# A change to a kernel

A Trainium2 kernel in raw Bass. Each change is traced through the code before it is run; then its result is given, and at the end why.

## The inputs

From the reference program:

~~~python
kernel_name = 'mk_decoder_preln_d1_seqx_r2_c53a22'
~~~

The reference program's inputs, by name, type and shape:

~~~text
x: float32 [8, 224, 512]
ctx_1024: float32 [8, 750, 512]
mask_BxS2_bk0: bool [8, 750]
L0_attn_qkv_w: float32 [768, 512]
L0_attn_qkv_alpha: float32 [768, 1]
L0_attn_bias_q: float32 [1, 16, 1, 1]
L0_attn_bias_k: float32 [1, 16, 1, 1]
L0_attn_q_alpha: float32 [1, 16, 1, 1]
L0_attn_q_zp: float32 [1, 16, 1, 1]
L0_attn_k_alpha: float32 [1, 16, 1, 1]
L0_attn_k_zp: float32 [1, 16, 1, 1]
L0_attn_v_alpha: float32 [1, 16, 1, 1]
L0_attn_v_zp: float32 [1, 16, 1, 1]
L0_attn_attn_alpha: float32 [1, 16, 1, 1]
L0_attn_attn_zp: float32 [1, 16, 1, 1]
L0_attn_proj_w: float32 [512, 256]
L0_attn_proj_b: float32 [512]
L0_attn_proj_alpha: float32 [512, 1]
L0_xattn_Wq: float32 [512, 32]
L0_xattn_bq: float32 [32]
L0_xattn_Wk: float32 [512, 32]
L0_xattn_bk: float32 [32]
L0_xattn_Wv: float32 [512, 32]
L0_xattn_bv: float32 [32]
L0_xattn_Wout: float32 [512, 512]
L0_xattn_bout: float32 [512]
L0_ffn_gamma: float32 [512]
L0_ffn_beta: float32 [512]
L0_ffn_Wr: float32 [512, 8]
L0_ffn_br: float32 [8]
L0_ffn_W1: float32 [8, 512, 2048]
L0_ffn_b1: float32 [8, 2048]
L0_ffn_W2: float32 [8, 2048, 512]
L0_ffn_b2: float32 [8, 512]
~~~

## The kernel

This version passes the check below. Parts that the changes do not touch are left out, as marked.

~~~python
from contextlib import ExitStack
import concourse.bass as bass
from concourse import mybir
F32 = mybir.dt.float32
F16 = mybir.dt.float16
BF16 = mybir.dt.bfloat16
I32 = mybir.dt.int32
U32 = mybir.dt.uint32
U8 = mybir.dt.uint8
ALU = mybir.AluOpType
ACT = mybir.ActivationFunctionType
AX = mybir.AxisListType
# ... lines 13 to 18 left out
class Uses:
# ... lines 20 to 25 left out
    def before(self, name, n):
        return n * self.per_batch[self.bank[name]] + self.nth[name]
    def upto(self, name, n):
        return n * self.per_batch[self.bank[name]] + self.nth[name] + 1
def decoder_layer(nc, A, out, scr):
    BATCH, SEQ, DIM = A["x"].shape
# ... lines 32 to 37 left out
    TILES = BATCH * 2
# ... lines 39 to 42 left out
    KC = 6
# ... lines 44 to 47 left out
    assert PT == 112 and KT == 125 and DIM == 512 and HD == 16 and XD == 32 and EXPERTS == 8
    SLOT = 128
    PICKS = 2 * BATCH * SEQ
# ... lines 51 to 53 left out
    CAP = BATCH * SLICE
    CAP_TILES = CAP // SLOT
    assert SLICE > SEQ and CAP % SLOT == 0
    FC = FF // 128
    PIECE = C4 * 128 + DIM
    RING = 4
    NSTAGE = 2
    EACH = 2
# ... lines 62 to 77 stand in the diff
        if q < ATT:
            order.append((("s", q), q % SRING))
        if 3 <= q < ATT + 3:
            order.append((("pt", q - 3), 2 + (q - 3) % 2))
        if q in (4, 12):
            order.append((("o", q // 8), 4))
        if q in (13, 21):
            order.append((("oT", q // 8 - 1), 3))
# ... lines 86 to 91 left out
    U = Uses(order)
    with ExitStack() as ctx:
        def sb(name, shape, dt):
            return ctx.enter_context(nc.sbuf_tensor(name, shape, dt))
        def sem(name):
            return ctx.enter_context(nc.semaphore(name))
        B = [ctx.enter_context(nc.psum_tensor(f"bank{i}", [128, 512], F32)) for i in range(8)]
        filled = [sem(f"filled{i}") for i in range(8)]
        drained = [sem(f"drained{i}") for i in range(8)]
# ... lines 101 to 144 left out
        mask8 = sb("mask8", [BATCH * KC, KT], U8)
        maskf = sb("maskf", [BATCH * KC, KT], F32)
        mbias = sb("mbias", [KT, BATCH * KC], F32)
# ... lines 148 to 153 left out
        class Region:
            def __init__(self, whole):
                self.whole, self.at = whole, 0
            def take(self, parts, n, dt=F32):
                words = n if dt in (F32, I32, U32) else (n + 1) // 2
                t = self.whole[0:parts, self.at:self.at + words]
                self.at += words
                assert self.at <= self.whole.shape[1], self.at
                return t if dt == F32 else t.bitcast(dt)
        lent = Region(w_exp[:, 1].rearrange("p a f n -> p (a f n)").bitcast(F32))
        ctx_in = lent.take(KT, KC * DIM).rearrange("p (k c) -> p k c", k=KC)
        ctxT = lent.take(128, C4 * CTX).rearrange("p (c k) -> p c k", c=C4)
        x_in = lent.take(PT, 2 * DIM).rearrange("p (j c) -> p j c", j=2)
        xn = lent.take(PT, 2 * DIM).rearrange("p (j c) -> p j c", j=2)
        xh = lent.take(128, C4 * SEQ, F16).rearrange("p (c t) -> p c t", c=C4)
        xl = lent.take(128, C4 * SEQ, F16).rearrange("p (c t) -> p c t", c=C4)
        kvT = lent.take(2 * XD, CTX)
        raw_at, q_at = lent.at, KC * DIM
        uq = lent.take(128, OC * SEQ).rearrange("p (o t) -> p o t", o=OC)
        Pb = lent.take(128, PRING * 2 * SEQ).rearrange("p (r h t) -> p r h t", r=PRING, h=2)
        Eb = lent.take(128, PRING * 2 * SEQ).rearrange("p (r h t) -> p r h t", r=PRING, h=2)
        x2n = lent.take(PT, 2 * DIM).rearrange("p (j c) -> p j c", j=2)
        x2T = lent.take(128, C4 * SEQ).rearrange("p (c t) -> p c t", c=C4)
        o32 = lent.take(PT, CH)
        oT = lent.take(128, CH // 128 * PT).rearrange("p (c t) -> p c t", c=CH // 128)
        work = sb("work", [128, WORK_WORDS], F32)
        own = Region(work[:, :])
# ... lines 181 to 186 left out
        late = Region(w_exp[:, 0, 0, EARLY:FC].rearrange("p f n -> p (f n)").bitcast(F32))
        E2 = late.take(128, KC * SEQ).rearrange("p (k t) -> p k t", k=KC)
        late = Region(w_exp[:, 0, 1, EARLY:FC].rearrange("p f n -> p (f n)").bitcast(F32))
# ... lines 190 to 193 left out
        qes, qos, kTs, vTs = [[tokens_last(r) for r in (own, late)] for _ in range(4)]
        vNs, vzs = [[tokens_first(r) for r in (own, late)] for _ in range(2)]
# ... lines 196 to 205 left out
        vr = own.take(PT, 2)
# ... lines 207 to 217 left out
        mx = own.take(PT, ATT * 2).rearrange("p (q h) -> p q h", h=2)
        nb = own.take(PT, ATT * 2).rearrange("p (q h) -> p q h", h=2)
        sums = own.take(PT, ATT * 2).rearrange("p (q h) -> p q h", h=2)
        ssa = own.take(PT, ATT * 2).rearrange("p (q h) -> p q h", h=2)
        ra = own.take(PT, ATT * 2).rearrange("p (q h) -> p q h", h=2)
# ... lines 223 to 231 left out
        prep = Region(lent.whole[:, raw_at:])
        qkv_raw = prep.take(128, OC * DIM).rearrange("p (t c) -> p t c", t=OC)
        wout_raw = prep.take(128, XREP * XD // 128 * DIM).rearrange("p (t c) -> p t c", t=DIM // 128)
        proj_raw = prep.take(128, DIM // 128 * CH).rearrange("p (t c) -> p t c", t=DIM // 128)
        prep2 = Region(lent.whole[:, q_at:q_at + C4 * CTX])
        qkv_int = prep2.take(128, OC * DIM, F16).rearrange("p (t c) -> p t c", t=OC)
        proj_int = prep2.take(128, DIM // 128 * CH).rearrange("p (t c) -> p t c", t=DIM // 128)
        ffn = Region(work[:, :])
        xg = ffn.take(128, 2 * DIM, F16)
        xgT = ffn.take(128, 8 * 128, F16).rearrange("p (c t) -> p c t", c=8)
        h32 = ffn.take(128, 2 * 512).rearrange("p (r n) -> p r n", r=2)
        hTh = ffn.take(128, FC * 128, F16).rearrange("p (f t) -> p f t", f=FC)
        hTl = ffn.take(128, FC * 128, F16).rearrange("p (f t) -> p f t", f=FC)
        ysb = ffn.take(128, DIM)
        more_stage = [ffn.take(128, PIECE) for _ in range(RING - NSTAGE)]
        allp = ffn.take(PT, TILES * 2 * EXPERTS).rearrange("p (t k e) -> p t k e", t=TILES, k=2)
        posy = ffn.take(PT, TILES * 2).rearrange("p (t k) -> p t k", t=TILES)
        total = ffn.take(PT, EXPERTS)
        tot_i = ffn.take(PT, EXPERTS, I32)
        tl = ffn.take(PT, EXPERTS)
        ends = [ffn.take(PT, EXPERTS) for _ in range(2)]
        base = ffn.take(PT, EXPERTS)
        shift = ffn.take(PT, EXPERTS)
        zsel = ffn.take(EXPERTS, EXPERTS)
        zsum = ffn.take(EXPERTS, 1)
        NTAB = FFN_TILES + 2
        tile_no = ffn.take(1, NTAB * EXPERTS).rearrange("p (t e) -> p t e", e=EXPERTS)
        past = ffn.take(1, NTAB * EXPERTS).rearrange("p (t e) -> p t e", e=EXPERTS)
        skip = ffn.take(1, EXPERTS)
        tile_f = ffn.take(1, NTAB)
        NOUT = 4
        fin = Region(work[:, :])
        y0 = fin.take(PT, NOUT * DIM).rearrange("p (r c) -> p r c", r=NOUT)
        y1 = fin.take(PT, NOUT * DIM).rearrange("p (r c) -> p r c", r=NOUT)
        rs = fin.take(PT, NOUT * DIM).rearrange("p (r c) -> p r c", r=NOUT)
        oo = fin.take(PT, NOUT * DIM).rearrange("p (r c) -> p r c", r=NOUT)
        crow = fin.take(2 * EXPERTS, DIM)
        coefT = stage[0:2 * EXPERTS].rearrange("p s n -> p (s n)")[:, 0:TILES * PT].rearrange("p (t n) -> p t n", t=TILES)
        coef = sb("coef", [PT, TILES, 2 * EXPERTS], F32)
        ssum = sb("ssum", [PT, TILES], F32)
        pos = sb("pos", [PT, TILES, 2], U32)
        posf = sb("posf", [PT, TILES, 2], F32)
        taken = sb("taken", [PT, EXPERTS], F32)
        first_place = sb("first_place", [PT, EXPERTS], F32)
        xg_tile = sb("xg_tile", [1, FFN_TILES + 2], I32)
        zero_at = sb("zero_at", [EXPERTS, 1], U32)
# ... lines 278 to 283 stand in the diff
        prep_p = sem("prep_p")
        ctx_loaded = sem("ctx_loaded")
        x_loaded = sem("x_loaded")
        stats = [sem(f"stats{k}") for k in range(4)]
        eps_added = [sem(f"eps_added{k}") for k in range(4)]
        rstd_ready = [sem(f"rstd_ready{k}") for k in range(4)]
        normed = [sem(f"normed{k}") for k in range(4)]
# ... lines 291 to 305 left out
        res_ready = sem("res_ready")
# ... lines 307 to 320 left out
        place_drained = sem("place_drained")
# ... lines 322 to 341 left out
        b2_loaded = sem("b2_loaded")
        coef_filled = sem("coef_filled")
        coefT_ready = sem("coefT_ready")
        res_loaded = [sem(f"res_loaded{r}") for r in range(NOUT)]
        y_gathered = [sem(f"y_gathered{r}") for r in range(NOUT)]
        c_filled = sem("c_filled")
        c_drained = sem("c_drained")
# ... lines 349 to 356 stand in the diff
        x_rows = A["x"].rearrange("b (j p) c -> p b j c", p=PT)
        ctx_rows = A["ctx"].rearrange("b (k p) c -> p b k c", p=KT)
        res_rows = scr["res"].rearrange("(b j p) c -> p b j c", p=PT, j=2)
        res_all = scr["res"].rearrange("(t p) c -> p t c", p=PT)
        out_all = out.rearrange("(t p) c -> p t c", p=PT)
        xg_slices = scr["xg"].rearrange("(e b h p) c -> p e (b h) c", e=EXPERTS, b=BATCH, h=2)
        xg_all = scr["xg"].rearrange("(t p) c -> p t c", p=SLOT)
# ... lines 364 to 379 left out
        def wait_apart(eng, *waits):
            waits = [(s, eng.to_reg(value)) for s, value in waits]
            eng.wait_ge(loaded, LOADED)
            for s, value in waits:
                eng.wait_ge(s, value)
# ... lines 385 to 406 left out
        ]
        for i, name in enumerate(("q_alpha", "q_zp", "k_alpha", "k_zp", "v_alpha", "v_zp", "bias_q", "bias_k")):
            loads.append((headp[:, i:i + 1], A[name].rearrange("a h b c -> h (a b c)")))
        for i, name in enumerate(("attn_alpha", "attn_zp", "v_alpha", "q_alpha", "k_alpha")):
            loads.append((rowp[:, i, :], over(A[name].rearrange(by_head), PT)))
        LOADED = 16 * len(loads)
        def splits(n):
# ... lines 414 to 449 stand in the diff
                with nc.allow_non_contiguous_dma(reason="small parameter vectors"):
                    sp.dma_start(dst, src).then_inc(loaded, 16)
            def load_x(n):
                sp.dma_start(x_in.unsqueeze(1), x_rows[:, bass.ds(n, 1)]).then_inc(x_loaded, 16)
            def load_ctx(n):
                sp.dma_start(ctx_in.unsqueeze(1), ctx_rows[:, bass.ds(n, 1)]).then_inc(ctx_loaded, 16)
            def load_residual(n):
                sp.dma_start(xpb.unsqueeze(1), x_rows[:, bass.ds(n, 1)]).then_inc(xr_loaded, 16)
            def store_batch(n, b):
                sp.wait_ge(res_ready, n + 1)
                sp.dma_start(res_rows[:, bass.ds(n, 1)], x1s[b].unsqueeze(1)).then_inc(res_stored, 16)
            def load_early(i):
                for k in range(EACH):
                    sp.wait_ge(split_done, i)
                    load_piece(sp, 0, i + k, k)
            def fill_zeros(n, b):
                if not (isinstance(n, int) and n == 0):
                    sp.wait_ge(scattered, 64 * (n - 1))
# ... lines 468 to 476 stand in the diff
                    load_ctx(n + 1)
# ... lines 478 to 485 stand in the diff
                    load_residual(n + 1)
            load_x(0)
            load_ctx(0)
            load_residual(0)
            sp.wait_ge(consts, CONSTS)
            sp.dma_start(y_all[:, FEWEST_TILES:], zeros16[:, :].bitcast(F32).unsqueeze(1).to_broadcast(
# ... lines 492 to 504 stand in the diff
                sp.wait_ge(split_done, EARLY)
                if f % RING >= NSTAGE:
                    sp.wait_ge(scattered, 64 * BATCH)
                load_piece(sp, 0, f, f % RING)
            sp.wait_ge(res_stored, 16 * BATCH)
            with sp.Fori(1, EXPERTS) as e:
                with sp.Fori(0, FC // RING) as i:
# ... lines 512 to 527 left out
        def _(pool):
# ... lines 529 to 565 left out
            def rstd_of(k, n):
                wait_apart(pool, (stats[k], n + 1))
                g.tensor_scalar(ve[:, k], mv[:, k, :, 1], EPS_LN, None, ALU.add).then_inc(eps_added[k], 1)
                pool.wait_ge(eps_added[k], n + 1)
                g.tensor_tensor(rstd[:, k], ve[:, k], powm[0:PT, :], ALU.pow).then_inc(rstd_ready[k], 1)
            def split_piece(w, e, f):
                k = f % RING
                before = EARLY // NSTAGE if k < NSTAGE else 0
                i = before + e * (FC // RING) + f // RING - EARLY // RING
# ... lines 575 to 578 left out
            def project(q, n, b):
                if q == LN_AT:
                    rstd_of(0, n)
            def context(q, n, b):
                pass
            def early(q, n, b):
# ... lines 585 to 589 left out
                if q in (15, 23):
# ... lines 591 to 593 left out
                    pool.wait_ge(drained[U.bank[u]], U.upto(u, n))
                    j = q // 8 - 1
                    g.tensor_tensor(x1s[b][:, j], x1s[b][:, j], xpb[:, j], ALU.add).then_inc(x1_ready, 1)
            def late(q, n, b):
                q -= 1
                if 0 <= q < ATT:
                    if q >= PRING:
                        u = ("pt", q - PRING)
                        pool.wait_ge(filled[U.bank[u]], U.upto(u, n))
                    wait_apart(pool, (ra_ready, n * ATT + q + 1))
                    for h in range(2):
                        H = 2 * (q % 8) + h
                        last = g.tensor_scalar(Pb[0:PT, q % PRING, h], Eb[0:PT, q % PRING, h],
                                               ra[:, q, h:h + 1], zH[:, H:H + 1], ALU.mult, ALU.add)
                    last.then_inc(affine_done, 1)
            def cross(q, n, b):
                if q == 0:
# ... lines 611 to 640 stand in the diff
            for i in range(EARLY, FC):
                split_piece(w_exp[:, 0], 0, i)
            def split_expert(e, place, first):
                if not first:
                    wait_apart(pool, (y_filled, first_tile(pool, e - 1)))
                for f in range(FC):
                    split_piece(w_exp[:, place], e, f)
            split_expert(1, 1, True)
            pool.wait_ge(routed, 1)
            with pool.Fori(1, EXPERTS // 2) as m:
                for place in range(2):
                    split_expert(2 * m + place, place, False)
# ... lines 653 to 665 left out
        def _(act):
# ... lines 667 to 669 left out
            def open_(u, n):
                act.wait_ge(filled[U.bank[u]], U.upto(u, n))
                return B[U.bank[u]]
            def copy_out(u, n, dst, src):
                act.wait_ge(filled[U.bank[u]], U.upto(u, n))
                s.activation(dst, src, ACT.Copy).then_inc(drained[U.bank[u]], 1)
            def project(q, n, b):
                if q in XT_AT:
                    j = XT_AT[q]
# ... lines 679 to 681 left out
                if q in QKV_AT:
                    p = QKV_AT[q]
# ... lines 684 to 687 left out
                    last.then_inc(drained[7], 1)
                if q == VN_AT:
                    copy_out("vN", n, vNs[b], B[7][0:PT, 0:CH].bitcast(F16).rearrange("p (j c) -> p j c", j=2))
            def context(q, n, b):
                if q in CTXT_AT and CTXT_AT[q] % 2 == 0:
                    k = CTXT_AT[q]
                    copy_out(("ctxT", k), n, ctxT[:, :, k * KT:(k + 1) * KT],
                             B[6][:, 0:4 * KT].rearrange("p (c t) -> p c t", c=C4))
                if q in KV_AT:
                    h = KV_AT[q]
                    bank = open_(("kv", h), n)
                    s.activation(kvT[:, h * CTX // 2:(h + 1) * CTX // 2], bank[0:2 * XD, 0:CTX // 2], ACT.Identity,
                                 bias=bkv[:, 0:1], accum_out=ksum[:, h:h + 1]).then_inc(drained[6], 1)
                if q == KVN_AT:
                    copy_out("kvN", n, kvN[:, :, 0:2 * XD], B[6][0:KT, 0:KC * 2 * XD].rearrange("p (k d) -> p k d", k=KC))
            def early(q, n, b):
                if 4 <= q < ATT + 4 and q % 2 == 0:
                    u = ("pt", q - 4)
                    if q - 4 >= PRING:
                        act.wait_ge(av_done, n * ATT + q - 4 - PRING + 1)
                    bank = open_(u, n)
                    s.activation(ptb[:, (q - 4) % PRING].rearrange("p k h t -> p (k h t)"), bank[0:PT, 0:4 * PT],
                                 ACT.Identity, bias=nmagic[0:PT, 0:1]).then_inc(drained[U.bank[u]], 1)
                if q in (14, 22):
                    copy_out(("oT", q // 8 - 1), n, oT, B[3][:, 0:2 * PT].rearrange("p (c t) -> p c t", c=2))
            def late(q, n, b):
                if q < ATT:
                    u = ("s", q)
                    act.wait_ge(nb_ready, n * ATT + q + 1)
                    if q >= PRING:
                        act.wait_ge(affine_done, n * ATT + q - PRING + 1)
# ... lines 719 to 724 left out
                    last.then_inc(drained[U.bank[u]], 1)
            def cross(q, n, b):
                if q in SPLIT_AT and splits(n):
                    k = SPLIT_AT[q]
                    act.wait_ge(piece_loaded[k], 32 * (n + 1))
                    s.activation(w_exp[:, 0, 0, bass.ds(EACH * n + k, 1), :], stage[:, k:k + 1, :], ACT.Copy)\
                        .then_inc(high_done, 1)
                if q == 2:
                    copy_out(("x2T", 0), n, x2T[:, :, 0:PT], B[5][:, 0:4 * PT].rearrange("p (c t) -> p c t", c=C4))
                if q == 4:
                    bank = open_("q2", n)
                    s.activation(q2, bank[0:XD, 0:SEQ], ACT.Identity, bias=bq2[:, 0:1]).then_inc(drained[5], 1)
                if q == 8:
                    copy_out("qn", n, qn, B[5][0:XD, 0:SEQ])
                if 9 <= q < 12:
                    a = q - 9
                    bank = open_(("st", a), n)
                    for k in (2 * a, 2 * a + 1):
                        last = s.activation(E2[0:KT, k], bank[0:KT, k % 2 * SEQ:(k % 2 + 1) * SEQ], ACT.Exp,
                                            bias=mbias[:, bass.ds(n * KC + k, 1)])
# ... lines 745 to 757 stand in the diff
                                            accum_out=psum8[:, j:j + 1])
# ... lines 759 to 765 stand in the diff
                act.wait_ge(zero_filled[b], 16 * BATCH)
            def load_xg(i):
                at = act.value_load(xg_tile[0:1, bass.ds(i, 1)], min_val=0, max_val=EXPERTS * CAP_TILES - 1)
                act.dma_start(xg.unsqueeze(1), xg_all[:, bass.ds(at, 1)]).then_inc(xg_loaded, 16)
            load_xg(0)
            act.wait_ge(xT_filled, 1)
            load_xg(1)
# ... lines 773 to 792 left out
        def _(pe):
            t = nc.tensor
            def close(mm, u):
                mm.then_inc(filled[U.bank[u]], 1)
            def open_(u, n):
                pe.wait_ge(drained[U.bank[u]], U.before(u, n))
                return B[U.bank[u]]
# ... lines 800 to 805 left out
            t.transpose(B[1][0:KT, 0:BATCH * KC], maskf[:, :], ident[0:BATCH * KC, 0:BATCH * KC]).then_inc(prep_p, 1)
# ... lines 807 to 821 left out
            def project(q, n, b):
                if q in XT_AT:
                    j = XT_AT[q]
# ... lines 825 to 830 left out
                if q in QKV_AT:
                    p = QKV_AT[q]
# ... lines 833 to 839 left out
                if q == VN_AT:
# ... lines 841 to 847 left out
            def context(q, n, b):
                if q in CTXT_AT:
                    k = CTXT_AT[q]
# ... lines 851 to 857 left out
                if q in KV_AT:
                    h = KV_AT[q]
# ... lines 860 to 864 left out
                if q == KVN_AT:
                    wait_apart(pe, (drained[6], U.before("kvN", n)), (kvc_ready, n + 1))
# ... lines 867 to 870 left out
                if q == COV_AT:
# ... lines 872 to 875 left out
            def early(q, n, b):
                pass
            def late(q, n, b):
                if q == 0:
                    pe.wait_ge(qkv_ready, n + 1)
                if q < ATT:
# ... lines 882 to 888 left out
                if 3 <= q < ATT + 3:
                    bank = open_(("pt", q - 3), n)
                    pe.wait_ge(p_ready, n * ATT + q - 3 + 1)
                    for k in range(2):
                        for h in range(2):
                            last = t.transpose(bank[0:PT, (2 * k + h) * PT:(2 * k + h + 1) * PT],
                                               Pb[0:PT, (q - 3) % PRING, h, k * PT:(k + 1) * PT], ident[0:PT, 0:PT])
                    close(last, ("pt", q - 3))
                if 4 <= q < ATT + 4:
                    r = q - 4
                    if r == 0:
                        pe.wait_ge(drained[7], U.upto("vN", n))
# ... lines 901 to 907 stand in the diff
                        H = 2 * (r % 8) + h
                        for k in range(2):
                            last = t.matmul(B[4][0:PT, H * HD:(H + 1) * HD], ptb[:, r % PRING, k, h],
                                            vNs[b][:, k, H * HD:(H + 1) * HD], start=(H == 0 and k == 0), stop=False,
                                            skip_group_check=True)
                    last.then_inc(av_done, 1)
                    if r % 8 == 7:
# ... lines 915 to 919 left out
                if q in (13, 21):
                    j = q // 8 - 1
                    pe.wait_ge(drained[4], U.upto(("o", j), n))
# ... lines 923 to 926 left out
                if q in (14, 22):
                    j = q // 8 - 1
                    bank = open_(("pj", j), n)
                    pe.wait_ge(drained[3], U.upto(("oT", j), n))
# ... lines 931 to 933 left out
            def cross(q, n, b):
# ... lines 935 to 947 left out
                if q == 5:
                    wait_apart(pe, (drained[5], U.before("y", n)), (drained[6], U.upto("C", n)))
# ... lines 950 to 976 left out
                    close(last, "av")
                if q == 13:
                    bank = open_("hT", n)
                    for j in range(2):
                        last = t.transpose(bank[0:XD, j * PT:(j + 1) * PT], hd[:, j], ident[0:PT, 0:PT])
                    close(last, "hT")
                if q in (14, 15):
# ... lines 984 to 998 stand in the diff
                            last = t.matmul(bank[0:PT, j * EXPERTS:(j + 1) * EXPERTS], x2T[:, c, j * PT:(j + 1) * PT], wr[:, c, :],
                                            start=(c == 0), stop=(c == C4 - 1))
                    close(last, "lg")
            def place(q, n, b):
                if q == 1:
                    pe.wait_ge(batch_marked, n + 1)
# ... lines 1005 to 1011 stand in the diff
                                     start=(i == 0), stop=(i == j))
# ... lines 1013 to 1019 stand in the diff
                for c in range(8):
                    last = t.transpose(B[4][:, :].bitcast(F16)[:, c * 128:(c + 1) * 128], xg[:, c * 128:(c + 1) * 128], ident16[:, :])
                last.then_inc(xT_filled, 1)
            for i in range(8):
                pe.wait_ge(drained[i], BATCH * U.per_batch[i])
            pe.wait_ge(place_drained, BATCH)
            pe.wait_ge(routed, 1)
            transpose_xg(0)
            with pe.Fori(0, EXPERTS // 2) as m:
                for place in range(2):
                    e, w = 2 * m + place, w_exp[:, place]
# ... lines 1031 to 1063 left out
        def _(dve):
            v = nc.vector
            class Chain:
                def __init__(self, s, n, per_batch):
                    self.s, self.base, self.k = s, n * per_batch, 0
                def __call__(self, ins, plain=False):
                    self.k += 1
                    ins.then_inc(self.s, 1)
                    if plain:
                        wait_apart(dve, (self.s, self.base + self.k))
                    else:
                        dve.wait_ge(self.s, self.base + self.k)
            prep = sem("prep_chain")
            chained = [0]
            def link(ins):
                chained[0] += 1
                ins.then_inc(prep, 1)
                dve.wait_ge(prep, chained[0])
# ... lines 1082 to 1120 left out
            link(v.tensor_scalar(mbias[:, :], B[1][0:KT, 0:BATCH * KC], MASKED, None, ALU.mult))
# ... lines 1122 to 1141 left out
            def open_(u, n):
                dve.wait_ge(filled[U.bank[u]], U.upto(u, n))
                return B[U.bank[u]]
            chains = {}
            def project(q, n, b):
                if q == LN_AT:
                    chains["va"] = Chain(va, n, VA_STEPS)
                    dve.wait_ge(x_loaded, 16 * (n + 1))
                    stats_of(0, n, chains["va"], x_in)
                link = chains.get("va")
                if q == LN_AT + 1:
                    norm(0, n, xn, x_in)
                if q in XT_AT:
                    j = XT_AT[q]
                    dve.wait_ge(xh_ready, 2 * n + j + 1)
                    t = slice(j * PT, (j + 1) * PT)
                    v.tensor_tensor(xl[:, :, t], B[7][:, 0:4 * PT].rearrange("p (c t) -> p c t", c=C4), xh[:, :, t],
                                    ALU.subtract).then_inc(drained[7], 1)
                if q == CLIP_AT:
                    dve.wait_ge(drained[7], U.upto(("qkv", 2), n))
# ... lines 1162 to 1169 left out
                if q == VN_AT + 1:
                    dve.wait_ge(drained[7], U.upto("vN", n))
# ... lines 1172 to 1176 left out
                    assert link.k == VA_STEPS, link.k
            def context(q, n, b):
                if q in CTXT_AT and CTXT_AT[q] % 2 == 1:
                    k = CTXT_AT[q]
                    bank = open_(("ctxT", k), n)
                    v.tensor_copy(ctxT[:, :, k * KT:(k + 1) * KT],
                                  bank[:, 0:4 * KT].rearrange("p (c t) -> p c t", c=C4)).then_inc(drained[6], 1)
                if q == KVN_AT - 1:
                    dve.wait_ge(drained[6], U.upto(("kv", 1), n))
                    Chain(vx, n, VX_STEPS)(v.scalar_tensor_tensor(kshift, ksum[:, 0:1], ksum[:, 1:2], kneg[:, :], ALU.add, ALU.mult))
                    v.tensor_scalar(kvT, kvT, kshift[:, 0:1], None, ALU.add).then_inc(kvc_ready, 1)
                if q == COV_AT:
                    v.tensor_copy(covC, open_("C", n)[0:XD, 0:XD]).then_inc(drained[6], 1)
            def early(q, n, b):
                if q == 0:
                    chains["vb"] = Chain(vb, n, VB_STEPS)
                if 4 <= q < ATT + 4 and q % 2 == 1:
                    u = ("pt", q - 4)
                    if q - 4 >= PRING:
                        dve.wait_ge(av_done, n * ATT + q - 4 - PRING + 1)
                    bank = open_(u, n)
                    v.tensor_scalar(ptb[:, (q - 4) % PRING].rearrange("p k h t -> p (k h t)"), bank[0:PT, 0:4 * PT],
                                    -MAGIC, None, ALU.add).then_inc(drained[U.bank[u]], 1)
                if 2 <= q < ATT + 2:
                    dve.wait_ge(affine_done, n * ATT + q - 2 + 1)
                    P = Pb[0:PT, (q - 2) % PRING]
                    v.tensor_scalar(P, P, MAGIC + Q8[0], MAGIC + Q8[1], ALU.max, ALU.min).then_inc(p_ready, 1)
                if q in (12, 20):
                    bank = open_(("o", q // 8 - 1), n)
                    v.tensor_tensor(o32.rearrange("p (h d) -> p h d", d=HD),
                                    bank[0:PT, 0:CH].rearrange("p (h d) -> p h d", d=HD),
                                    oscale[:, :].unsqueeze(2).to_broadcast([PT, HEADS, HD]),
                                    ALU.mult).then_inc(drained[4], 1)
                if q in (15, 23):
# ... lines 1211 to 1214 left out
                    v.tensor_tensor(x1s[b][:, j], bank[0:PT, :], palpha[:, :], ALU.mult).then_inc(drained[2], 1)
            def late(q, n, b):
                link = chains["vb"]
                if 1 <= q < ATT + 1:
                    H = slice(2 * ((q - 1) % 8), 2 * ((q - 1) % 8) + 2)
                    u = ("s", q - 1)
                    dve.wait_ge(drained[U.bank[u]], U.upto(u, n))
                    link(v.tensor_tensor(ssa[:, q - 1], sums[:, q - 1], rowp[:, 0, H], ALU.mult))
                    v.reciprocal(ra[:, q - 1], ssa[:, q - 1]).then_inc(ra_ready, 1)
                if q < ATT:
# ... lines 1225 to 1228 left out
                if q == STEPS - 1:
                    assert link.k == VB_STEPS, link.k
            def cross(q, n, b):
                if q == 0:
                    chains["vc"] = Chain(vc, n, VC_STEPS)
                    dve.wait_ge(x1_ready, 2 * (n + 1))
                    stats_of(1, n, chains["vc"], x1s[b])
                link = chains["vc"]
                if q == 1:
                    norm(1, n, x2n, x1s[b])
                if q == 3:
                    v.tensor_copy(x2T[:, :, PT:SEQ], open_(("x2T", 1), n)[:, 0:4 * PT].rearrange("p (c t) -> p c t", c=C4))\
                        .then_inc(drained[5], 1)
                if q == 5:
                    dve.wait_ge(drained[5], U.upto("q2", n))
                    bank = open_("y", n)
                    v.tensor_tensor(zq, bank[0:XD, 0:SEQ], q2, ALU.mult)
                    v.tensor_copy(qnat, bank[0:PT, 256:256 + 2 * XD].rearrange("p (j d) -> p j d", j=2)).then_inc(drained[5], 1)
                if q == 6:
                    v.tensor_scalar(vr, open_("var", n)[0:PT, 0:2], 0.0, 1.0 / ((CTX - 1) * DIM), ALU.max, ALU.mult)\
                        .then_inc(drained[5], 1)
# ... lines 1250 to 1256 left out
                if q == 12:
                    bank = open_("av", n)[0:PT, 0:2 * (XD + 1)].rearrange("p (j d) -> p j d", j=2)
                    link(v.reciprocal(rden, bank[:, :, XD]))
                    for j in range(2):
                        last = v.tensor_scalar(hd[:, j], bank[:, j, 0:XD], rden[:, j:j + 1], None, ALU.mult)
                    last.then_inc(drained[5], 1)
                if q in (14, 15):
                    j = q - 14
                    if j == 0:
# ... lines 1266 to 1282 stand in the diff
                                                      ALU.subtract, ALU.mult)
                    last.then_inc(normed[3], 1)
                    wait_apart(dve, (normed[3], n + 1), (rstd_ready[3], n + 1))
                    for j in range(2):
# ... lines 1287 to 1305 stand in the diff
                        last = v.tensor_scalar(prob[:, j], pe8[:, j], pr8[:, j:j + 1], None, ALU.mult)
                    link(last, plain=True)
                    for j in range(2):
                        last = v.max(top8[:, j], prob[:, j])
                    link(last, plain=True)
                    for j in range(2):
                        last = v.max_index(idx8[:, j], top8[:, j], prob[:, j])
                    link(last)
                    link(v.tensor_copy(idxf, idx8[:, :, 0:2]))
                    v.tensor_copy(score[:, bass.ds(2 * n, 2), :], top8[:, :, 0:2])
                    for j in range(2):
                        for k in range(2):
# ... lines 1318 to 1324 stand in the diff
                    two = pick[:, bass.ds(2 * n, 2)]
                    dve.wait_ge(picked, n + 1)
                    v.tensor_tensor(marks, two[:, :, 0, :], two[:, :, 1, :], ALU.add).then_inc(batch_marked, 1)
                link = chains["vp"]
                if q == 2:
                    wait_apart(dve, (place_filled, n + 1))
                    link(v.tensor_tensor(slot, B[4][0:PT, 0:16].rearrange("p (j e) -> p j e", j=2),
                                         taken[:, :].unsqueeze(1).to_broadcast([PT, 2, EXPERTS]), ALU.add))
                    v.tensor_tensor(taken[:, :], taken[:, :], B[4][0:PT, 16:24], ALU.add).then_inc(place_drained, 1)
                if q == 3:
                    two = pick[:, bass.ds(2 * n, 2)]
                    for k in range(2):
                        last = v.tensor_tensor(prod[:, :, k], two[:, :, k, :], slot, ALU.mult)
                    link(last)
                    link(v.tensor_reduce(posf[:, bass.ds(2 * n, 2), :], prod, AX.X, ALU.add))
# ... lines 1340 to 1346 stand in the diff
                ins.then_inc(route, 1)
                if plain:
                    wait_apart(dve, (route, routing[0]))
                else:
                    dve.wait_ge(route, routing[0])
            dve.wait_ge(place_drained, BATCH)
            dve.wait_ge(placed, BATCH)
            dve.wait_ge(res_stored, 16 * BATCH)
# ... lines 1355 to 1432 left out
def kernel(**inputs):
# ... lines 1434 to 1439 left out
    for short, name in _INS.items():
        a = _np.ascontiguousarray(inputs[name])
        arrays[f"in_{short}_dram"] = a
        args[short] = nc.dram_tensor(f"in_{short}_dram", a.shape, _mybir.dt.from_np(a.dtype), kind="ExternalInput").ap()
    batch, seq, dim = args["x"].shape
    tokens = batch * seq
# ... lines 1446 to 1455 left out
    return r.results[0]["out_0_dram"].reshape(batch, seq, dim)
~~~

## The check

Each version is built for the chip and then run in the instruction-level simulator with its race detector on. The run must end, and the outputs must be finite and agree with the reference within bounds. A version can fail by a data race, a semaphore race, a deadlock, NaN or inf, wrong values, a read of memory that it has not written, or a refusal by the build. The simulator fills memory that was never written with NaN and refuses most reads of bytes that still belong to an earlier tile.

## Change 1, to the kernel above

~~~diff
--- before.py
+++ after.py
@@ -62,16 +62,18 @@
     ATT = 16
     STEPS = ATT + 8
     SRING, PRING = 2, 3
-    CTXT_AT = {0: 0, 1: 1, 4: 2, 8: 3, 10: 4, 11: 5}
-    KV_AT = {12: 0, 14: 1}
-    KVN_AT, COV_AT = 16, 18
-    LN_AT = 13
-    XT_AT = {15: 0, 16: 1}
-    QKV_AT = {17: 0, 19: 1, 20: 2}
-    CLIP_AT, VN_AT = 21, 22
-    CROSS_STEPS = 24
-    CROSS_AT = list(range(24))
-    SPLIT_AT = {9: 0, 20: 1}
+    CTXT_AT = {0: 0, 2: 1, 5: 2, 8: 3, 10: 4, 12: 5}
+    KV_AT = {16: 0, 17: 1}
+    KVN_AT, COV_AT = 19, 21
+    LN_AT = 1
+    XT_AT = {3: 0, 4: 1}
+    QKV_AT = {7: 0, 9: 1, 11: 2}
+    CLIP_AT, VN_AT = 12, 14
+    CROSS_STEPS, ROUTER_STEPS = 16, 8
+    CROSS_AT = [4, 5, 6, 7, 8, 9, 10, 11, 12, 13, 14, 15, 16, 17, 18, 19]
+    ROUTER_AT = [0, 1, 2, 3, 4, 5, 6, 7]
+    PLACE_AT = [18, 21, 21, 22, 23]
+    SPLIT_AT = {6: 0, 14: 1}
     EARLY = EACH * (BATCH - 2)
     order = []
     for q in range(STEPS):
@@ -278,6 +280,7 @@
         tile_tab = sb("tile_tab", [1, EXPERTS + 1], I32)
         b1raw = sb("b1raw", [128, 128], F32)
         b1T = sb("b1T", [128, EXPERTS * FC], F32)
+        print("left", nc.sbuf_bytes_remaining, own.at, ffn.at, fin.at, lent.at, raw_at, q_at, prep.at)
         loaded = sem("loaded")
         consts = sem("consts")
         prep_v = sem("prep_v")
@@ -349,8 +352,9 @@
         route = sem("route")
         out_stored = [sem(f"out_stored{r}") for r in range(NOUT)]
         vc = sem("vc")
+        vr_chain = sem("vr_chain")
         vx = sem("vx")
-        VA_STEPS, VB_STEPS, VC_STEPS, VX_STEPS, VP_STEPS = 3, 2 * ATT, 11, 1, 3
+        VA_STEPS, VB_STEPS, VC_STEPS, VR_STEPS, VX_STEPS, VP_STEPS = 3, 2 * ATT, 4, 7, 1, 3
         PREP_V = 5
         CONSTS = 26
         block = ctx.enter_context(nc.Block())
@@ -414,36 +418,41 @@
             return not isinstance(n, int) or n < BATCH - 2
         def first_tile(eng, e):
             return eng.value_load(tile_tab[0:1, bass.ds(e, 1)], min_val=0, max_val=FFN_TILES)
-        def pipeline(eng, early, late, context, cross, place, project):
-            def batch(n, b, cross_too=True, place_too=True, last=False):
+        def pipeline(eng, early, late, context, cross, router, place, project):
+            def along(q, n, b, cross_too=True, router_too=True):
+                for c in range(ROUTER_STEPS):
+                    if router_too and ROUTER_AT[c] == q:
+                        router(c, n - 2, b)
+                for c in range(CROSS_STEPS):
+                    if cross_too and CROSS_AT[c] == q:
+                        cross(c, n - 1, 1 - b)
+                for c in range(len(PLACE_AT)):
+                    if router_too and PLACE_AT[c] == q:
+                        place(c, n - 2, b)
+            def batch(n, b, cross_too=True, router_too=True, last=False):
                 for q in range(STEPS + 1):
                     if q < STEPS:
                         early(q, n, b)
                     if q > 0:
                         context(q - 1, n, b)
-                        for c in range(CROSS_STEPS):
-                            if cross_too and CROSS_AT[c] == q - 1:
-                                cross(c, n - 1, 1 - b)
-                        if place_too:
-                            place(q - 1, n - 2, b)
+                        along(q - 1, n, b, cross_too, router_too)
                         if not last:
                             project(q - 1, n + 1, 1 - b)
                     if q < STEPS:
                         late(q, n, b)
             for q in range(STEPS):
                 project(q, 0, 0)
-            batch(0, 0, cross_too=False, place_too=False)
-            batch(1, 1, place_too=False)
+            batch(0, 0, cross_too=False, router_too=False)
+            batch(1, 1, router_too=False)
             with eng.Fori(1, BATCH // 2 - 1) as m:
                 batch(2 * m, 0)
                 batch(2 * m + 1, 1)
             batch(BATCH - 2, 0)
             batch(BATCH - 1, 1, last=True)
-            for q in range(CROSS_STEPS):
-                place(q, BATCH - 2, 0)
-                cross(q, BATCH - 1, 1)
             for q in range(STEPS):
-                place(q, BATCH - 1, 1)
+                along(q, BATCH, 0)
+            for q in range(STEPS):
+                along(q, BATCH + 1, 1, cross_too=False)
         @block.sync
         def _(sp):
             for k, (dst, src) in enumerate(loads):
@@ -468,9 +477,11 @@
                 for h in range(2):
                     sp.dma_start(xg_slices[:, :, bass.ds(2 * n + h, 1), :].rearrange("p e u c -> p (e u) c"),
                                  zeros16[0:SLICE // 2, :].unsqueeze(1).to_broadcast([SLICE // 2, EXPERTS, 2 * DIM])).then_inc(zero_filled[b], 16)
-            def batch(n, b, more_x=True, more=True, before=True):
+            def batch(n, b, more_x=True, more=True, before=True, store=True):
                 if before and more:
                     load_early(EACH * (n - 1))
+                if store:
+                    store_batch(n - 2, b)
                 if more:
                     last = ("ctxT", KC - 1)
                     sp.wait_ge(filled[U.bank[last]], U.upto(last, n))
@@ -478,8 +489,6 @@
                 if more_x:
                     sp.wait_ge(normed[0], n + 2)
                     load_x(n + 2)
-                if before:
-                    store_batch(n - 1, 1 - b)
                 fill_zeros(n, b)
                 if more:
                     sp.wait_ge(x1_ready, 2 * (n + 1))
@@ -492,13 +501,14 @@
                 [SLOT, FFN_TILES - FEWEST_TILES, DIM])).then_inc(y_zeroed, 16)
             sp.wait_ge(normed[0], 1)
             load_x(1)
-            batch(0, 0, before=False)
-            batch(1, 1)
+            batch(0, 0, before=False, store=False)
+            batch(1, 1, store=False)
             with sp.Fori(1, BATCH // 2 - 1) as m:
                 batch(2 * m, 0)
                 batch(2 * m + 1, 1)
             batch(BATCH - 2, 0, more_x=False)
             batch(BATCH - 1, 1, more_x=False, more=False)
+            store_batch(BATCH - 2, 0)
             store_batch(BATCH - 1, 1)
             sp.wait_ge(picked, BATCH)
             for f in range(EARLY, FC):
@@ -611,30 +621,32 @@
                     rstd_of(1, n)
                 if q == 1:
                     pool.wait_ge(x1_ready, 2 * (n + 1))
+                    pool.wait_ge(res_ready, n)
                     for j in range(2):
                         last = g.tensor_tensor(x2[:, j], x1s[b][:, j], boutb[:, :], ALU.add)
                     last.then_inc(x1b_ready, 1)
                 if q == 6:
                     pool.wait_ge(drained[U.bank["var"]], U.upto("var", n))
                     g.tensor_tensor(sg, vr, powh[0:PT, :], ALU.pow).then_inc(sg_ready, 1)
-                if q == 16:
-                    rstd_of(2, n)
-                if q == 17:
-                    rstd_of(3, n)
                 if q in SPLIT_AT and splits(n):
                     k = SPLIT_AT[q]
                     f = bass.ds(EACH * n + k, 1)
                     wait_apart(pool, (high_done, EACH * n + k + 1))
                     g.tensor_tensor(w_exp[:, 0, 1, f, :], stage[:, k:k + 1, :], w_exp[:, 0, 0, f, :],
                                     ALU.subtract).then_inc(split_done, 1)
+            def router(q, n, b):
+                if q == 0:
+                    rstd_of(2, n)
+                if q == 1:
+                    rstd_of(3, n)
             def place(q, n, b):
-                if q == 5:
+                if q == 4:
                     wait_apart(pool, (placed, n + 1), (zero_filled[b], 16 * (n - b) + 32), (xs_ready, n + 1))
                     for j in range(2):
                         for k in range(2):
                             g.indirect_dma_start(scr["xg"], bass.IndirectOffsetOnAxis(ap=place_now[:, j, k:k + 1], axis=0),
                                                  xs[:, j], None).then_inc(scattered, 16)
-            pipeline(pool, early, late, context, cross, place, project)
+            pipeline(pool, early, late, context, cross, router, place, project)
             pool.wait_ge(placed, BATCH)
             g.iota(tile_no, pattern=[[1, FFN_TILES + 2], [0, EXPERTS]], base=0, channel_multiplier=0,
                    allow_small_or_imprecise_dtypes=True).then_inc(numbered, 1)
@@ -745,13 +757,14 @@
                     last.then_inc(drained[5], 1)
                 if q == 13:
                     copy_out("hT", n, hdT, B[5][0:XD, 0:SEQ])
-                if q == 19:
+            def router(q, n, b):
+                if q == 3:
                     copy_out(("x4T", 0), n, x2T[:, :, 0:PT], B[5][:, 0:4 * PT].rearrange("p (c t) -> p c t", c=C4))
                     act.wait_ge(scattered, 64 * n)
                     for j in range(2):
                         last = s.activation(xs[:, j, 0:DIM], x2n[:, j], ACT.Copy)
                     last.then_inc(xsh_ready, 1)
-                if q == 23:
+                if q == 7:
                     act.wait_ge(mlg_ready, n + 1)
                     for j in range(2):
                         last = s.activation(pe8[:, j], lg[:, j], ACT.Exp, bias=mlg[:, j:j + 1],
@@ -759,7 +772,7 @@
                     last.then_inc(pe_ready, 1)
             def place(q, n, b):
                 pass
-            pipeline(act, early, late, context, cross, place, project)
+            pipeline(act, early, late, context, cross, router, place, project)
             act.wait_ge(routed, 1)
             act.wait_ge(scattered, 64 * BATCH)
             for b in range(2):
@@ -901,7 +914,7 @@
                     if r % 8 == 0:
                         open_(("o", r // 8), n)
                     if r == 0 and not (isinstance(n, int) and n < 2):
-                        pe.wait_ge(place_drained, n - 1)
+                        pe.wait_ge(place_drained, n - 2)
                     u = ("pt", r)
                     pe.wait_ge(drained[U.bank[u]], U.upto(u, n))
                     for h in range(2):
@@ -984,15 +997,16 @@
                     j = q - 14
                     bank = open_(("wo", j), n)
                     close(t.matmul(bank[0:PT, :], hdT[:, j * PT:(j + 1) * PT], woutS[:, :], start=True, stop=True), ("wo", j))
-                if q in (19, 20):
-                    j = q - 19
+            def router(q, n, b):
+                if q in (3, 4):
+                    j = q - 3
                     if j == 0:
                         pe.wait_ge(xn4_ready, n + 1)
                     bank = open_(("x4T", j), n)
                     for c in range(C4):
                         last = t.transpose(bank[:, c * PT:(c + 1) * PT], x2n[:, j, c * 128:(c + 1) * 128], ident[0:PT, 0:PT])
                     close(last, ("x4T", j))
-                if q == 21:
+                if q == 5:
                     bank = open_("lg", n)
                     for j in range(2):
                         for c in range(C4):
@@ -1005,7 +1019,7 @@
                     if isinstance(n, int) and n >= BATCH - 2:
                         pe.wait_ge(drained[4], 2 * BATCH)
                     else:
-                        pe.wait_ge(drained[4], U.before(("o", 0), n + 2))
+                        pe.wait_ge(drained[4], U.upto(("o", 1), n + 2))
                     for j in range(2):
                         for i in range(j + 1):
                             t.matmul(B[4][0:PT, 8 * j:8 * j + 8], (tri16 if i == j else ones16)[0:PT, 0:PT], marks[:, i],
@@ -1013,7 +1027,7 @@
                     for i in range(2):
                         last = t.matmul(B[4][0:PT, 16:24], ones16[0:PT, 0:PT], marks[:, i], start=(i == 0), stop=(i == 1))
                     last.then_inc(place_filled, 1)
-            pipeline(pe, early, late, context, cross, place, project)
+            pipeline(pe, early, late, context, cross, router, place, project)
             def transpose_xg(i):
                 pe.wait_ge(xg_loaded, 16 * (i + 1))
                 pe.wait_ge(xT_ready, i)
@@ -1266,17 +1280,22 @@
                         dve.wait_ge(x1b_ready, n + 1)
                     bank = open_(("wo", j), n)
                     v.tensor_tensor(x2[:, j], bank[0:PT, :], x2[:, j], ALU.add).then_inc(drained[5], 1)
-                if q == 16:
+                if q == 15:
+                    assert link.k == VC_STEPS, link.k
+            def router(q, n, b):
+                if q == 0:
+                    chains["vr"] = link = Chain(vr_chain, n, VR_STEPS)
                     dve.wait_ge(drained[5], U.upto(("wo", 1), n))
                     stats_of(2, n, link, x2)
-                if q == 17:
+                link = chains["vr"]
+                if q == 1:
                     norm(2, n, x2n, x2)
                     dve.wait_ge(normed[2], n + 1)
                     stats_of(3, n, link, x2n)
                     for j in range(2):
                         last = v.tensor_tensor(x1s[b][:, j], x2[:, j], x2n[:, j], ALU.add)
                     last.then_inc(res_ready, 1)
-                if q == 18:
+                if q == 2:
                     wait_apart(dve, (stats[3], n + 1))
                     for j in range(2):
                         last = v.scalar_tensor_tensor(x2n[:, j], x2n[:, j], mv[:, 3, j, 0:1], gammab[:, :],
@@ -1287,19 +1306,19 @@
                         last = v.scalar_tensor_tensor(x2n[:, j], x2n[:, j], rstd[:, 3, j:j + 1], betab[:, :],
                                                       ALU.mult, ALU.add)
                     last.then_inc(xn4_ready, 1)
-                if q == 20:
+                if q == 4:
                     v.tensor_copy(x2T[:, :, PT:SEQ], open_(("x4T", 1), n)[:, 0:4 * PT].rearrange("p (c t) -> p c t", c=C4))\
                         .then_inc(drained[5], 1)
                     dve.wait_ge(xsh_ready, n + 1)
                     for j in range(2):
                         last = v.tensor_tensor(xs[:, j, DIM:2 * DIM], x2n[:, j], xs[:, j, 0:DIM], ALU.subtract)
                     last.then_inc(xs_ready, 1)
-                if q == 22:
+                if q == 6:
                     v.tensor_tensor(lg, open_("lg", n)[0:PT, 0:2 * EXPERTS].rearrange("p (j e) -> p j e", j=2),
                                     brb[:, :].unsqueeze(1).to_broadcast([PT, 2, EXPERTS]), ALU.add).then_inc(drained[5], 1)
                     dve.wait_ge(drained[5], U.upto("lg", n))
                     v.tensor_reduce(mlg, lg, AX.X, ALU.max, negate=True).then_inc(mlg_ready, 1)
-                if q == 23:
+                if q == 7:
                     dve.wait_ge(pe_ready, n + 1)
                     link(v.reciprocal(pr8, psum8))
                     for j in range(2):
@@ -1318,7 +1337,7 @@
                             last = v.tensor_scalar(pick[:, bass.ds(2 * n + j, 1), k, :], iota8[:, :].unsqueeze(1),
                                                    idxf[:, j, k:k + 1], None, ALU.is_equal)
                     last.then_inc(picked, 1)
-                    assert link.k == VC_STEPS, link.k
+                    assert link.k == VR_STEPS, link.k
             def place(q, n, b):
                 if q == 0:
                     chains["vp"] = Chain(vp, n, VP_STEPS)
@@ -1340,7 +1359,7 @@
                     wait_apart(dve, (scattered, 64 * n))
                     v.tensor_copy(place_now, posf[:, bass.ds(2 * n, 2), :]).then_inc(placed, 1)
                     assert link.k == VP_STEPS, link.k
-            pipeline(dve, early, late, context, cross, place, project)
+            pipeline(dve, early, late, context, cross, router, place, project)
             routing = [0]
             def link(ins, plain=False):
                 routing[0] += 1
~~~

### Trace

1. Hunks in order.
 - The step tables are redrawn. Cross shrinks to 16 steps at q=4..19, router gets 8 steps at q=0..7, and `PLACE_AT = [18, 21, 21, 22, 23]`. Projection moves to q=1..15 (bank 7), context to q=0..21 (bank 6), and splits to cross steps 6 and 14.
 - A `print` reads `nc.sbuf_bytes_remaining` and region offsets.
 - Semaphore `vr_chain` is added, with VC_STEPS 4 and VR_STEPS 7.
 - `pipeline` calls `along`: router(n-2), cross(n-1), place(n-2), plus two tail passes.
 - SP: `store_batch(n - 2, b)` moves ahead of the ctx load, and the tail stores two batches.
 - Pool: adds `pool.wait_ge(res_ready, n)`, moves rstd 2 and 3 to router, and scatters at place 4.
 - ACT, PE and DVE: old cross steps 16..23 become router 0..7. PE changes the `place_drained` wait to n-2 and the bank 4 wait to `U.upto(("o", 1), n + 2)`.

2. Print: `own`, `ffn`, `fin`, `lent`, `raw_at`, `q_at` and `prep` are all assigned above that line. Whether the builder has `sbuf_bytes_remaining` is not shown, and no fault can be built on it.

3. Bank 5 order. Do `U.before` and `U.upto` still match issue order? Iteration n issues x4T0, x4T1, lg of n-2 at q=3,4,5. Then come x2T ... wo1 of n-1 (cross 14 and 15 at q=18,19). Over batches this reads x2T(m)..wo1(m), x4T(m), lg(m), x2T(m+1): batch-major, as the old code issued it. At q=5 `along` calls router before cross, so lg still precedes cross 1. The list for bank 5 is left out, but the relative order did not change.

4. `x2n` and `x2T`, now shared by two batches in one iteration.
 - DVE `norm(1, n, x2n, x1s[b])` runs at q=5. Readers of the older batch are PE x4T0/x4T1 and ACT's copy to `xs`. DVE router 4 at q=4 has done `open_(("x4T", 1), n)` and `dve.wait_ge(xsh_ready, n + 1)`, and itself read x2n for the low half. All are ordered before q=5.
 - `x2T` is rewritten by ACT cross 2 (q=6) after a fill that PE issues behind the lg matmuls. PE matmuls complete in program order, so the read is over.

5. `x2`: Pool cross 1 of batch m rewrites it at q=5. The reader is router 0/1 of m-1. `res_ready` rises once per batch, after the residual add, so `res_ready >= m` means m-1 is finished. For m=0 the value is 0; for m=1 (iteration 2) it is 1, set by DVE at q=1. This closes the new hazard without a cycle, since DVE router 1 needs only Pool router 0.

6. `x1s[b]`: router 1 of n-2 writes the residual at q=1 of iteration n. SP stores it in its batch n after `res_ready >= n-1`. DVE overwrites the buffer at q=15. The wait there lies in left-out lines 1211 to 1214; the old SP stored the same batch one iteration earlier, so a count covering n-2 still serves. Does SP arrive in time? Before the store it runs `load_early(2(n-1))`, needing `split_done` 2(n-1), all from iteration n-1. SP's end of batch n-1 needs scatter n-3 and x1_ready 2n, both from iteration n-1. No cycle.

7. SP remainder. `fill_zeros(n)` waits `scattered` 64(n-1), met by Pool place 4 at q=23 of iteration n. Ahead of it stand load_ctx(n+1) and load_x(n+2); behind it only load_residual(n+1), first used at q=1 of n+1. Scatter m needs `zero_filled[b] >= 16(m-b)+32`: 32 for m=0, 64 for m=2, which is the fill of m itself, issued two iterations before. For n=1 the scattered wait is 0. Tail: stores BATCH-2 and BATCH-1 wait on router in `along(q, BATCH, 0)` and `along(q, BATCH + 1, 1)`, with the right parities.

8. Bank 4. Place 1 issues at q=21, after AV r=15 (q=19). It waits drained[4] >= 2(m+2)+2, i.e. the o1 drain of the running iteration, by DVE at early 20. Place 2 on DVE reads at the same q, after `place_filled`. The next user is AV r=0 of iteration n: places 0..n-3 have run, which is n-2 drains, exactly the new wait. n=2 gives 0. In the tail both places wait 2*BATCH. The second place needs `batch_marked`, which DVE issues after reading the first place's results. The old wait n-1 would have hung here; the new one does not.

9. Context. kvT is rewritten at q=16,17. Its likely readers are the st matmuls, filled no later than cross 11 (q=15), and kvN's the av matmuls, filled by cross 12 (q=16), against the kvN write at q=19. Lines 950 to 976 are left out, yet those fills bound the issue points and PE runs in order. covC at 21 follows cross 5 at q=9. DVE step 18 precedes PE's kvN, which waits `kvc_ready`.

10. Projection lands in parity 1-b buffers at q=12..15, whose last AV reads ended at q=19 of the previous iteration. The single-buffered xn, xh, xl keep their own order.

11. Chain counts. Router has two stats plus reciprocal, prob, max, max_index and idxf: 7 if each stats call links once. 4+7 equals the old 11. Place has slot, prod, reduce = 3, with `place_now` copied inside step 3. Pool's last step, 4, fits the five entries.

12. xs: ACT router 3 waits `scattered` 64*m, met at q=23 of the previous iteration. Router 7 pairs `mlg_ready` and `pe_ready` at the same q without circularity. Splits: ACT cross 6/14 wait for pieces loaded before the store.

13. Weighing: no fault followed from the printed lines. The riskiest new access is Pool's write of `x2` while the older batch finishes; `pool.wait_ge(res_ready, n)` closes it. Residual doubt sits in the left-out order table, the x1s wait and the print's attribute. The forecast is a pass.

Verdict before the run: it passes the check (chance of passing: 79 in 100).

### Result

The version passed the check.

## Why change 1 passed

A near version deadlocked:

~~~text
DeadlockException: Deadlock detected!
simulate(): machine quiescent with 17 timeline(s) still parked — deadlock:
  Core 0: DVE waits for an instruction of its own.
  The program has branches, so an instruction said to be still to come may never run.
  Core 0: DVE is stuck at I-8563 (BNStatsAggregate, kernel.py:1147): vc (Sem211) is 7 and must be >= 12. DVE I-8405 (BNStats, kernel.py:1144) adds 1 on each pass of its loop, and DVE is stuck in that loop at I-8563; 61 more instructions would add to it.
  Core 0: ACT is stuck at 
~~~

From that version to this one:

~~~diff
--- before.py
+++ after.py
@@ -353,6 +353,7 @@
         out_stored = [sem(f"out_stored{r}") for r in range(NOUT)]
         vc = sem("vc")
+        vr_chain = sem("vr_chain")
         vx = sem("vx")
-        VA_STEPS, VB_STEPS, VC_STEPS, VX_STEPS, VP_STEPS, CROSS_CHAIN = 3, 2 * ATT, 11, 1, 3, 4
+        VA_STEPS, VB_STEPS, VC_STEPS, VR_STEPS, VX_STEPS, VP_STEPS = 3, 2 * ATT, 4, 7, 1, 3
         PREP_V = 5
         CONSTS = 26
@@ -1281,9 +1282,8 @@
                     v.tensor_tensor(x2[:, j], bank[0:PT, :], x2[:, j], ALU.add).then_inc(drained[5], 1)
                 if q == 15:
-                    assert link.k == CROSS_CHAIN, link.k
+                    assert link.k == VC_STEPS, link.k
             def router(q, n, b):
                 if q == 0:
-                    chains["vr"] = link = Chain(vc, n, VC_STEPS)
-                    link.k = CROSS_CHAIN
+                    chains["vr"] = link = Chain(vr_chain, n, VR_STEPS)
                     dve.wait_ge(drained[5], U.upto(("wo", 1), n))
                     stats_of(2, n, link, x2)
@@ -1338,5 +1338,5 @@
                                                    idxf[:, j, k:k + 1], None, ALU.is_equal)
                     last.then_inc(picked, 1)
-                    assert link.k == VC_STEPS, link.k
+                    assert link.k == VR_STEPS, link.k
             def place(q, n, b):
                 if q == 0:
~~~

The place most easily broken is the Vector engine's counted chain. `Chain` waits for `self.base + self.k` with base `n * per_batch`, which assumes all of one batch's increments precede the next batch's. The new schedule breaks that: in iteration n, router of n-2 sits at q=0..7 and cross of n-1 starts at q=4.

The near version ran both on `vc` at 11 per batch, with `link.k = CROSS_CHAIN` (4). In iteration 2, cross of batch 0 had given 4 and the router's two statistics links 2. At q=4 the statistics of batch 1 add one, so `vc` is 7, while base 11 plus 1 demands 12. The missing five links (reciprocal, prob, max, max_index, idxf) stand at router step 7, q=7, behind that wait on the same engine. The message says this: DVE is stuck at I-8563, `vc` "is 7 and must be >= 12", and "DVE waits for an instruction of its own".

Here `Chain(vr_chain, n, VR_STEPS)` gives the router its own semaphore at 7 per batch and leaves `vc` 4 per batch. Each semaphore is then batch-major: batch 1's first cross link needs 4 + 1 = 5 and finds 5. The deciding rule comes from the code's `Chain` arithmetic, confirmed by the message.

On a chip. No chip run of this version is shown, and a pass in the simulator leaves that open.

The trace in hindsight. The forecast was right, but by checks of buffers and bank counts rather than by the chain. Step 11, "4+7 equals the old 11", recounts correctly and tests totals only; it never asks whether batch 1's cross links come before batch 0's last router links, so the need for `vr_chain` went unnamed. Steps 6 and 9 rested partly on left-out lines, step 11 on the left-out body of `stats_of`, and step 3 on the left-out order table. The pass settles those for the simulator, and the doubt about the `print` attribute in step 2.

To carry over. When a change lets one batch's later steps interleave with the next batch's earlier steps on one engine, check that no counted semaphore with base `n * per_batch` is incremented by the next batch before all of the first batch's increments of it. Matching totals per batch is not enough.
